# A change to a kernel

A Trainium2 kernel in raw Bass. Each change is traced through the code before it is run; then its result is given, and at the end why.

## The inputs

From the reference program:

~~~python
kernel_name = 'mk_seq_preln_d2_jaxref_r8_2044e9'
~~~

The reference program's inputs, by name, type and shape:

~~~text
L0_attn_hidden_states: float32 [8, 256, 128]
L0_attn_W_qkv: float32 [2048, 128]
L0_attn_conv_w: float32 [2048, 1, 4]
L0_attn_W_z: float32 [1024, 128]
L0_attn_W_b: float32 [16, 128]
L0_attn_W_a: float32 [16, 128]
L0_attn_dt_bias: float32 [16]
L0_attn_A_log: float32 [16]
L0_attn_norm_weight: float32 [64]
L0_attn_W_out: float32 [128, 1024]
L0_ffn_gate_w: float32 [8, 128]
L0_ffn_gate_b: float32 [8]
L0_ffn_w1: float32 [8, 128, 176]
L0_ffn_b1: float32 [8, 176]
L0_ffn_w3: float32 [8, 128, 176]
L0_ffn_b3: float32 [8, 176]
L0_ffn_w2: float32 [8, 176, 128]
L0_ffn_b2: float32 [8, 128]
L0_ffn_sw1: float32 [128, 176]
L0_ffn_sb1: float32 [176]
L0_ffn_sw3: float32 [128, 176]
L0_ffn_sb3: float32 [176]
L0_ffn_sw2: float32 [176, 128]
L0_ffn_sb2: float32 [128]
L1_attn_ln1_g: float32 [128]
L1_attn_ln1_b: float32 [128]
L1_attn_ln2_g: float32 [128]
L1_attn_ln2_b: float32 [128]
L1_attn_Wqkv: float32 [128, 384]
L1_attn_Wo: float32 [128, 128]
L1_attn_W1: float32 [128, 512]
L1_attn_b1: float32 [512]
L1_attn_W2: float32 [512, 128]
L1_attn_b2: float32 [128]
L1_ffn_shared_up: float32 [1, 128, 512]
L1_ffn_shared_down: float32 [1, 512, 128]
L1_ffn_routed_up: float32 [8, 128, 512]
L1_ffn_routed_down: float32 [8, 512, 128]
L1_ffn_router_w: float32 [128, 8]
~~~

## The kernel

This version passes the check below. Parts that the changes do not touch are left out, as marked.

~~~python
from contextlib import ExitStack
import numpy as np
import concourse.bass as bass
from concourse import mybir
F32 = mybir.dt.float32
BF16 = mybir.dt.bfloat16
ALU = mybir.AluOpType
ACT = mybir.ActivationFunctionType
X_AXIS = mybir.AxisListType.X
XY_AXIS = mybir.AxisListType.XY
P = 128
SEQS, SEQ = 8, 256
CH = SEQ // P
PAIRS, G = SEQS // 2, 2 * CH
KH, VH, DH = 8, 16, 64
QK_TILES, V_TILES = 4, 8
MIX = 2 * QK_TILES + V_TILES
NP = MIX // 2
TAPS = 4
BATCH = 4
NB = VH // BATCH
BLOCK = 32
QUADS = P // BLOCK
HEADS = CH * VH
E = 8
# ... lines 26 to 28 left out
AH, AD, AP = 16, 8, 32
AG = 4
HT1 = 4
NEG = -1e30
C_ID, C_UPTO, C_BEYOND = 0, 128, 256
C_COS = 384
C_SIN = C_COS + CH * 2 * AD
C_CAUSAL = C_SIN + CH * 2 * AD
C_RESET = C_CAUSAL + 128
C_END = C_RESET + G * E
ATANH = [1.0 / k for k in (15, 13, 11, 9, 7, 5, 3)]
A_MOST = 80.0
NORMS = ((0, G), (0, CH), (0, CH), (CH, G), (CH, G), (0, G), (0, G))
N_LN, N_HT, N_RT = len(NORMS), 4, 2
AV = 32
S_UNITS = tuple((sq, c, g0, AG if c == 0 else AG // 2) for sq in range(2) for c, g0 in ((0, 0), (1, 0), (1, 2)))
T_UNITS = tuple((sq, kc, g0, AG // 2 if kc == 0 else AG) for sq in range(2) for kc, g0 in ((0, 0), (0, 2), (1, 0)))
UNITS = len(S_UNITS)
N_UP = HT1 * (E + 2)
N_DOWN = E + 2
LEVEL32 = (7, 5)
LEVEL64 = (6, 7, 5, 6)
MERGE64 = (7, 5, 6, 7)
INV_STEPS = 2 * BLOCK - 2
PAIR_BANK = (0, 1, 2, 4, 3, 4, 3, 4)
KK_BANK = (2, 4)
BA_AT = 256
UP_ORDER = (*range(E, E + 4), *range(E), E + 4, E + 5)
AHEAD = 4
DOWN0 = (4, 0, 2, 4)
ARENA = 44032
AT_MIX, AT_REST = 11520, 13568
DVE_STEPS2 = 161
POOL_STEPS2 = 1
def constants():
    c = np.zeros((P, C_END), np.float32)
    i = np.arange(P)
    c[:, C_ID:C_ID + P] = np.eye(P)
    c[:, C_UPTO:C_UPTO + P] = i[:, None] <= i[None, :]
    c[:, C_BEYOND:C_BEYOND + P] = i[:, None] > i[None, :]
    inv_freq = np.float32(10000.0) ** (-(np.arange(0, AD, 2, dtype=np.float32) / np.float32(AD)))
    theta = np.arange(SEQ, dtype=np.float32)[:, None] * inv_freq[None, :].astype(np.float32)
    cos, sin = np.repeat(np.cos(theta), 2, 1), np.repeat(np.sin(theta), 2, 1)
    sin[:, 0::2] *= -1
    for j in range(CH):
        for q, scale in enumerate((AD ** -0.5, 1.0)):
            at = (j * 2 + q) * AD
            c[:, C_COS + at:C_COS + at + AD] = cos[j * P:(j + 1) * P] * scale
            c[:, C_SIN + at:C_SIN + at + AD] = sin[j * P:(j + 1) * P] * scale
    c[:, C_CAUSAL:C_CAUSAL + P] = np.where(i[None, :] > i[:, None], NEG, 0)
    c[:, C_RESET:] = 1
    c[:, C_RESET:C_END:E] = 0
    return c
class Steps:
    def __init__(self, engine, sem, seq, per_seq):
        self.engine, self.sem, self.seq, self.per_seq, self.n = engine, sem, seq, per_seq, 0
    def did(self, instruction):
        self.n += 1
        instruction.then_inc(self.sem, 1)
    def settle(self, but=0):
        if self.n > but:
            self.engine.wait_ge(self.sem, self.seq * self.per_seq + self.n - but)
def program(nc, t, out):
    with ExitStack() as ctx:
        def sb(name, shape, dt=F32):
            return ctx.enter_context(nc.sbuf_tensor(name, shape, dt))
        def sem(name):
            return ctx.enter_context(nc.semaphore(name))
# ... lines 97 to 119 left out
        m_rt = sb("m_rt", [P, E])
# ... lines 121 to 123 left out
        h_tok = sb("h_tok", [P, G, P])
# ... lines 125 to 128 left out
        arena = sb("arena", [P, ARENA])
        taken = {1: 0, 2: AT_REST}
        def carve(phase, shape, at=None):
            n = int(np.prod(shape))
            if at is None:
                at = taken[phase]
            taken[phase] = max(taken[phase], at + n)
            assert at + n <= ARENA
            names = "abcd"[:len(shape)]
            v = arena[:, at:at + n]
            if len(shape) == 1:
                return v
            return v.rearrange(f"p ({' '.join(names)}) -> p {' '.join(names)}", **dict(zip(names[1:], shape[1:])))
# ... lines 142 to 150 left out
        m_up = carve(1, [E + 1, HT1 * P], at=0)
        m_down = carve(1, [E + 1, HT1, P], at=(E + 1) * HT1 * P)
# ... lines 153 to 195 left out
        score = sb("score", [P, G, E])
# ... lines 197 to 199 left out
        is2 = sb("is2", [P, G, E])
        rank = sb("rank", [P, G, E])
        room = sb("room", [P, G])
        rw = sb("rw", [P, G, E + 1])
        rwT = sb("rwT", [P, G * P])
        hid0 = carve(2, [UP0, G * P])
        gate3 = [carve(2, [G * P]) for _ in range(4)]
        prod = [carve(2, [2, G * P]) for _ in range(2)]
# ... lines 208 to 216 left out
        pair_in = carve(2, [G, P])
        x2 = carve(2, [G, P])
        h0 = carve(2, [G, P])
        xp = carve(2, [G, P])
        hid1 = [carve(2, [HT1, G * P]) for _ in range(2)]
        act_pad = sb("act_pad", [P, 1])
        pool_pad = sb("pool_pad", [P, 3])
        hT0 = carve(2, [G * P])
        hT = carve(2, [G * P])
        v_aug = carve(2, [G, AH, AV])
        a_den = sb("a_den", [P, G, AH])
        ps = ctx.enter_context(nc.psum_tensor("ps", [P, 8, 512], F32))
        names = (
# ... lines 230 to 241 left out
            "up_psum gate_done prod_ready hid_ready down_psum "
            "v_pad qkv_psum rot_ready vaug_ready qkT_psum qT_ready s_scores a_shifted max_ready "
            "q2_psum q2_ready st_psum probs_ready av_psum oT_ready oturn_psum aout_ready aoT_psum aoT_ready wo_psum xp_ready h_pool "
            "mup_psum mgelu mdown_psum mlp_added mdown_used x_final x_stored "
        ).split()
        s = {n: sem(n) for n in names}
        block = ctx.enter_context(nc.Block())
        def after(engine, name, count):
            if count > 0:
                engine.wait_ge(s[name], count)
        def stages(it):
            return 0 <= it < SEQS, 0 <= it + 1 < SEQS, 0 <= it + 2 < SEQS
        def squared(i):
            return dm[i % 2][:, 0:VH // 2, :].rearrange("p h (a d) -> p (h a) d", d=DH)
        def hz_slot(i, c):
            return hz[:, (CH * i + c) % 3, :, :]
        def over_heads(ap, n):
            return ap.unsqueeze(1).to_broadcast([ap.shape[0], n, ap.shape[1]])
        def over_last(ap, n):
            return ap.unsqueeze(2).to_broadcast([ap.shape[0], ap.shape[1], n])
        def over_last3(ap, n):
            return ap.unsqueeze(3).to_broadcast([ap.shape[0], ap.shape[1], ap.shape[2], n])
        def tokens(dram, seq):
            return dram[bass.ds(seq, 1), :, :].rearrange("a (c p) d -> p (a c) d", p=P)
        def pair(dram, i):
            return dram[bass.ds(2 * i, 2), :, :].rearrange("a (c p) d -> p (a c) d", p=P)
        def conv_tile(f, m):
            return mix_qk[f % 2][:, m, :] if m < 2 * QK_TILES else mix_v[:, m - 2 * QK_TILES, :]
        def khead(k):
            return k % QK_TILES, DH * (k // QK_TILES)
        @block.sync
        def _(sp):
            sp.dma_start(con[:, :], t["consts"]).then_inc(s["consts_in"], 16)
            sp.dma_start(x_ln[:, :, :], tokens(t["x"], 0)).then_inc(s["ln_loaded"], 16)
            sp.dma_start(w_ba[:, :], t["w_ba"]).then_inc(s["w_a_in"], 16)
            sp.dma_start(w_mix, t["w_mix"]).then_inc(s["w_a_in"], 16)
            sp.dma_start(w_z, t["w_z"]).then_inc(s["w_a_in"], 16)
            sp.dma_start(w_out[:, :, :], t["w_out"]).then_inc(s["w_a_in"], 16)
            sp.dma_start(x_in[:, :, :], tokens(t["x"], 0)).then_inc(s["x_loaded"], 16)
            for it in range(-2, SEQS):
                has_i, has_n, has_f = stages(it)
                if has_f and it + 3 < SEQS:
                    sp.wait_ge(s["d_h_ready"], it + 3)
                    sp.dma_start(x_ln[:, :, :], tokens(t["x"], it + 3)).then_inc(s["ln_loaded"], 16)
                if has_i:
                    sp.wait_ge(s["x_updated"], CH * (it + 1))
                    sp.dma_start(tokens(out, it), x_res[:, :, :]).then_inc(s["x1_stored"], 16)
                    if it + 1 < SEQS:
                        sp.dma_start(x_in[:, :, :], tokens(t["x"], it + 1)).then_inc(s["x_loaded"], 16)
                if it + 2 == SEQS - 1:
                    sp.wait_ge(s["mix_psum"], NP * SEQS)
                    sp.dma_start(w1, t["w1"]).then_inc(s["w1_in"], 16)
                if it + 1 == SEQS - 1:
                    sp.wait_ge(s["b64_psum"], 4 * SEQS)
                    sp.wait_ge(s["um_blocks"], QUADS * SEQS)
                    sp.dma_start(a_wqkv, t["a_wqkv"]).then_inc(s["w_c_in"], 16)
                    sp.dma_start(a_wo, t["a_wo"]).then_inc(s["w_c_in"], 16)
                    sp.dma_start(a_w1, t["a_w1"]).then_inc(s["w_c_in"], 16)
                    sp.dma_start(a_w2, t["a_w2"]).then_inc(s["w_c_in"], 16)
                    sp.dma_start(m_up[:, 0, :], t["shared_up"][0, :, :]).then_inc(s["w_d_in"], 16)
                    sp.dma_start(m_up[:, 1:E + 1, :], t["routed_up"]).then_inc(s["w_d_in"], 16)
                    sp.dma_start(m_down[:, 0, :, :], t["shared_down"]).then_inc(s["m_down_in"], 16)
                    sp.dma_start(m_down[:, 1:E + 1, :, :], t["routed_down"]).then_inc(s["m_down_in"], 16)
            sp.wait_ge(s["x1_stored"], 16 * SEQS)
            sp.dma_start(pair_in[:, :, :], pair(out, 0)).then_inc(s["pair_loaded"], 16)
            with sp.Fori(0, PAIRS - 1) as it:
                sp.wait_ge(s["merged"], G * it + G)
                sp.dma_start(pair_in[:, :, :], pair(out, it + 1)).then_inc(s["pair_loaded"], 16)
                sp.wait_ge(s["x_final"], it + 2)
                sp.dma_start(pair(out, it), x2[:, :, :]).then_inc(s["x_stored"], 16)
            sp.wait_ge(s["x_final"], PAIRS + 1)
            sp.dma_start(pair(out, PAIRS - 1), x2[:, :, :]).then_inc(s["x_stored"], 16)
            sp.wait_ge(s["x_stored"], 16 * PAIRS + 1)
        @block.gpsimd
        def _(pool):
            for dst, name in ((w3[:, :], "w3"), (b1[:, :], "b1"), (b3[:, :], "b3"),
# ... lines 318 to 326 left out
            pool.dma_start(w2r[0:H1R, E, :], t["w2r"][0:H1R, E // 2, :]).then_inc(s["w_b_in"], 16)
            pool.dma_start(b2[0:E + 1, :], t["b2"]).then_inc(s["w_b_in"], 16)
            pool.memset(half_power[:, :], -0.5)
            pool.memset(pool_pad[:, 1:2], 0.0).then_inc(s["x_stored"], 1)
            pool.memset(pool_pad[:, 2:3], 0.0).then_inc(s["x_final"], 1)
            pool.memset(act_pad[:, :], 0.0).then_inc(s["act_step"], 1)
            pool.memset(rw[:, :, E:E + 1], 1.0)
            pool.memset(pool_pad[:, 0:1], 0.0).then_inc(s["setup_pool"], 1)
            pool.memset(um[:, :, :], 0.0).then_inc(s["setup_pool"], 1)
            pool.memset(tt[:, :, :], 0.0).then_inc(s["setup_pool"], 1)
# ... lines 337 to 341 left out
            def inverse_root_of_norm(f):
                pool.wait_ge(s["d_ln_var"], f + 1)
                pool.tensor_tensor(rstd[:, 0:CH], var_eps[:, 0:CH], half_power[:, 0:CH], ALU.pow)\
                    .then_inc(s["d_ln_rstd"], 1)
# ... lines 346 to 362 left out
            def root_of_squares(i, c):
                pool.wait_ge(s["o_var"], CH * i + c + 1)
                pool.tensor_tensor(o_rstd[:, :], ssq[:, :], half_power[:, 0:VH], ALU.pow).then_inc(s["o_rstd_ready"], 1)
# ... lines 366 to 383 left out
            def inverse_root(i, k):
                lo, hi = NORMS[k]
                pool.wait_ge(s["ln_var"], i * N_LN + k + 1)
                pool.tensor_tensor(rstd[:, lo:hi], var_eps[:, lo:hi], half_power[:, lo:hi], ALU.pow)\
                    .then_inc(s["ln_rstd"], 1)
            def pair_layers(it, more):
                me = Steps(pool, s["pool_step2"], it, POOL_STEPS2)
                for k in range(1, 6):
                    inverse_root(it, k)
                pool.wait_ge(s["xp_ready"], it + 1)
                me.did(pool.tensor_tensor(x2[:, :, :], x2[:, :, :], xp[:, :, :], ALU.add))
                me.settle()
                pool.tensor_tensor(x2[:, :, :], x2[:, :, :], over_heads(a_b2[:, :], G), ALU.add)\
                    .then_inc(s["h_pool"], 1)
                inverse_root(it, 6)
                pool.wait_ge(s["h_ready"], it * N_LN + 7)
                pool.tensor_tensor(x2[:, :, :], x2[:, :, :], h_tok[:, :, :], ALU.add).then_inc(s["h_pool"], 1)
                if more:
                    inverse_root(it + 1, 0)
                    assert me.n == POOL_STEPS2, ("POOL_STEPS2", me.n)
            inverse_root(0, 0)
            pool.memset(v_aug[:, :, :, AD:AV], 0.0).then_inc(s["v_pad"], 1)
            pool.wait_ge(s["v_pad"], 1)
            pool.memset(v_aug[:, :, :, AD:AD + 1], 1.0)
            with pool.Fori(0, PAIRS - 1) as it:
                pair_layers(it, True)
            pair_layers(PAIRS - 1, False)
        @block.scalar
        def _(act):
            act.dma_start(conv_w[:, :, :], t["conv_w"]).then_inc(s["small_in"], 16)
# ... lines 414 to 435 left out
            def decay_matrix(n, k):
                c, b = k // NB, k % NB
                if b == 0:
                    after(act, "o_psum", 4 * (n - 2) + 2 * (c + 1))
                    after(act, "o_var", CH * (n - 1))
                act.wait_ge(s["sum_psum"], CH * NB * n + k + 1)
                for h in range(BATCH):
                    v = BATCH * b + h
                    ins = act.activation(dm[n % 2][:, BATCH * k + h, :], ps[:, k % 2, h * P:(h + 1) * P], ACT.Exp,
                                         bias=log_beta[n % 2][:, c, v:v + 1])
                ins.then_inc(s["dm_ready"], 1)
# ... lines 447 to 547 left out
            def turned_heads(i, c, j):
                act.wait_ge(s["hzT_psum"], 4 * i + 2 * c + j + 1)
                if c == 0:
                    act.wait_ge(s["r_ready"], 2 * (i + 1))
                else:
                    act.wait_ge(s["y_psum"], CH * i + 1)
                act.activation(hzT[:, 4 * j:4 * (j + 1), :], ps[:, (6 if c == 0 else 5 + j), :].rearrange("p (a b) -> p a b", b=P),
                               ACT.Copy).then_inc(s["hzT_ready"], 1)
# ... lines 556 to 641 left out
                    turned_heads(i, 1, 1)
                if has_f:
                    decay_matrix(f, 3)
            def turned_first(i):
                act.wait_ge(s["hT_psum"], i * N_HT + 1)
                act.activation(hT0, ps[:, 7, :], ACT.Copy).then_inc(s["hT_ready"], 1)
            def pair_layers(it, more):
                def transpose_out(k, gb=None):
                    act.wait_ge(s["hT_psum"], it * N_HT + k + 1)
                    src = ps[:, 7, :]
                    if gb is None:
                        act.activation(hT, src, ACT.Copy).then_inc(s["hT_ready"], 1)
                    else:
                        act.activation(hT, src, ACT.Identity, bias=ln_gb[:, 2 * gb + 1:2 * gb + 2],
                                       scale=ln_gb[:, 2 * gb:2 * gb + 1]).then_inc(s["hT_ready"], 1)
                def load_table(function):
                    act.wait_ge(s["act_step"], it * 2 + (1 if function == ACT.Exp else 2))
                    act.activation(act_pad[:, :], act_pad[:, :], function).then_inc(s["act_step"], 1)
                def router(k):
                    act.wait_ge(s["shift_ready"], it * N_RT + k + 1)
                    act.activation(rexp[:, :, :], logit[:, :, :], ACT.Exp).then_inc(s["rexp_done"], 1)
                router(0)
                act.wait_ge(s["w_b_in"], 16 * 10)
# ... lines 665 to 670 left out
                        act.wait_ge(s["prod_ready"], it * UP0 + k + 1)
                        act.activation(hid0[:, i - 1:i + 1, :], prod[(k // 2) % 2], ACT.Silu)\
                            .then_inc(s["hid_ready"], 1)
                load_table(ACT.Exp)
                transpose_out(1, gb=0)
                for c in range(G):
                    act.wait_ge(s["qkv_psum"], it * G + c + 1)
# ... lines 678 to 702 left out
                act.wait_ge(s["aoT_psum"], it + 1)
                act.activation(a_outT, ps[:, 4, :], ACT.Copy).then_inc(s["aoT_ready"], 1)
                load_table(ACT.Gelu)
                transpose_out(2, gb=1)
                for i in range(HT1):
                    act.wait_ge(s["mup_psum"], it * N_UP + i + 1)
                    act.activation(hid1[0][:, i, :], ps[:, i, :], ACT.Gelu, bias=a_b1[:, i:i + 1])\
                        .then_inc(s["mgelu"], 1)
                transpose_out(3)
                router(1)
                for e in range(E + 1):
                    for i in range(HT1):
                        act.wait_ge(s["mup_psum"], it * N_UP + HT1 * (e + 1) + i + 1)
                        act.activation(hid1[e % 2][:, i, :], ps[:, i, :], ACT.Gelu).then_inc(s["mgelu"], 1)
                    if more and e == AHEAD + 1:
                        turned_first(it + 1)
            turned_first(0)
            with act.Fori(0, PAIRS - 1) as it:
                pair_layers(it, True)
            pair_layers(PAIRS - 1, False)
        @block.tensor
        def _(pe):
            pe.wait_ge(s["consts_in"], 16)
# ... lines 726 to 1047 left out
            def turn_first(i):
                pe.wait_ge(s["h_ready"], i * N_LN + 1)
                for c in range(G):
                    mm = pe.transpose(ps[:, 7, c * P:(c + 1) * P], h_tok[:, c, :], ident)
                mm.then_inc(s["hT_psum"], 1)
            def pair_layers(it, more):
                def turn_tokens(k, src, ln):
                    pe.wait_ge(s["h_ready"], it * N_LN + ln + 1)
                    for c in range(G):
                        mm = pe.transpose(ps[:, 7, c * P:(c + 1) * P], src[:, c, :], ident)
                    mm.then_inc(s["hT_psum"], 1)
                    pe.wait_ge(s["hT_ready"], it * N_HT + k + 1)
                def route(src, w):
                    for c in range(G):
                        mm = pe.matmul(ps[:, 6, E * c:E * (c + 1)], src[:, c * P:(c + 1) * P], w, start=True, stop=True)
                    mm.then_inc(s["lg_psum"], 1)
# ... lines 1064 to 1067 left out
                for k, i in enumerate(UP_ORDER):
                    if k >= 3:
                        pe.wait_ge(s["prod_ready"], it * UP0 + k - 2)
                    if k == 2:
                        pe.wait_ge(s["x_final"], it + 1)
                    for j, w in enumerate((w1, w3)):
                        mm = pe.matmul(ps[:, 2 * (k % 3) + j, :], w[:, i * P:(i + 1) * P], hT0, start=True, stop=True)
                    mm.then_inc(s["up_psum"], 1)
# ... lines 1076 to 1080 left out
                for c in range(G):
# ... lines 1082 to 1096 left out
                    pe.matmul(o, hid0[:, E + 4, cs], w2[:, E, :], start=True, stop=False)
                    pe.matmul(o, hid0[:, E + 5, cs], w2r[:, E, :], start=False, stop=False)
                    pe.matmul(o, rwT[:, cs], b2[:, :], start=False, stop=True).then_inc(s["down_psum"], 1)
                turn_tokens(1, h_tok, 4)
                pe.wait_ge(s["w_c_in"], 16 * 9)
                for c in range(G):
                    pe.matmul(ps[:, c, 0:3 * P], hT[:, c * P:(c + 1) * P], a_wqkv, start=True, stop=True)\
                        .then_inc(s["qkv_psum"], 1)
                def turn_qk(c):
                    pe.wait_ge(s["rot_ready"], it * G + c + 1)
                    if c >= 2:
                        pe.wait_ge(s["qT_ready"], (it * G + c - 1) * 2)
                    for q in range(2):
                        for g in range(AG):
                            mm = pe.transpose(ps[:, 4 + 2 * (c % 2) + q, g * P:(g + 1) * P],
                                              qk_tok[:, c, q, AG * g:AG * (g + 1), :].rearrange("p h d -> p (h d)"),
# ... lines 1113 to 1210 left out
                    mm = pe.matmul(ps[:, 0, c * P:(c + 1) * P], a_outT[:, c * P:(c + 1) * P], a_wo,
                                   start=True, stop=True)
                mm.then_inc(s["wo_psum"], 1)
                turn_tokens(2, h_tok, 5)
                for i in range(HT1):
                    pe.matmul(ps[:, i, :], a_w1[:, i * P:(i + 1) * P], hT, start=True, stop=True)\
                        .then_inc(s["mup_psum"], 1)
                pe.wait_ge(s["mgelu"], it * N_UP + HT1)
                for c in range(G):
                    for i in range(HT1):
                        mm = pe.matmul(ps[:, 4, c * P:(c + 1) * P], hid1[0][:, i, c * P:(c + 1) * P], a_w2[:, i, :],
                                       start=(i == 0), stop=(i == HT1 - 1))
                mm.then_inc(s["mdown_psum"], 1)
                turn_tokens(3, h_tok, 6)
                pe.wait_ge(s["w_d_in"], 16 * 3)
                pe.wait_ge(s["m_down_in"], 16 * 2)
                route(hT, m_rt[:, :])
                def up(e):
                    for i in range(HT1):
                        if e >= 1:
                            pe.wait_ge(s["mgelu"], it * N_UP + HT1 * e + i + 1)
                        pe.matmul(ps[:, i, :], m_up[:, e, i * P:(i + 1) * P], hT, start=True, stop=True)\
                            .then_inc(s["mup_psum"], 1)
                def down(e):
                    pe.wait_ge(s["mgelu"], it * N_UP + HT1 * (e + 2))
                    if e >= 2:
                        pe.wait_ge(s["mdown_used"], it * E + e - 1)
                    for c in range(G):
                        for i in range(HT1):
                            mm = pe.matmul(ps[:, 4 + e % 2, c * P:(c + 1) * P], hid1[e % 2][:, i, c * P:(c + 1) * P],
                                           m_down[:, e, i, :], start=(i == 0), stop=(i == HT1 - 1))
                    mm.then_inc(s["mdown_psum"], 1)
                up(0)
                for e in range(E + 1):
                    if e < E:
                        up(e + 1)
                    down(e)
                    if more and e == AHEAD:
                        turn_first(it + 1)
            turn_first(0)
            with pe.Fori(0, PAIRS - 1) as it:
                pair_layers(it, True)
            pair_layers(PAIRS - 1, False)
        @block.vector
        def _(dve):
            dve.wait_ge(s["consts_in"], 16)
# ... lines 1257 to 1266 left out
            def norm_before(me, src, chunks, prefix):
                lo, hi = chunks
                for c in range(lo, hi):
                    me.did(dve.bn_stats(stats[:, c, :], src[:, c, :]))
                me.settle()
                dve.memset(pad[:, :], 0.0)
                for c in range(lo, hi):
                    me.did(dve.bn_aggr(mv[:, c, :], stats[:, c, :]))
                me.settle()
                dve.tensor_scalar(var_eps[:, lo:hi], mv[:, lo:hi, 1], 1e-5, None, ALU.add).then_inc(s[prefix + "ln_var"], 1)
            def norm_after(me, src, dst, chunks, prefix, count):
                dve.wait_ge(s[prefix + "ln_rstd"], count)
                for c in range(*chunks):
                    ins = dve.tensor_scalar(dst[:, c, :], src[:, c, :], mv[:, c, 0:1], rstd[:, c:c + 1],
                                            ALU.subtract, ALU.mult)
                    if c < chunks[1] - 1:
                        me.did(ins)
                ins.then_inc(s[prefix + "h_ready"], 1)
# ... lines 1285 to 1380 left out
            def g16(i, hs):
                return over_last(ends[i % 2][:, 0, hs], DH)
            def halves(bank):
                return ps[:, bank, :].rearrange("p (h d) -> p h d", d=DH)
# ... lines 1385 to 1495 left out
            def first_norm(me, i, part):
                if part == 0:
                    dve.wait_ge(s["pair_loaded"], 16 * i + 16)
                    norm_before(me, pair_in, NORMS[0], "")
                else:
                    norm_after(me, pair_in, h_tok, NORMS[0], "", i * N_LN + 1)
            def pair_layers(it, more):
                me = Steps(dve, s["dve_step2"], it, DVE_STEPS2)
                def norm(k, src, dst):
                    norm_before(me, src, NORMS[k], "")
                    norm_after(me, src, dst, NORMS[k], "", it * N_LN + k + 1)
                def route(k, with_bias):
                    dve.wait_ge(s["lg_psum"], it * N_RT + k + 1)
                    lg = ps[:, 6, 0:G * E].rearrange("p (c e) -> p c e", c=G)
                    me.did(dve.tensor_reduce(rmax[:, :], lg, X_AXIS, ALU.max))
                    me.settle()
                    dve.tensor_tensor(logit[:, :, :], lg, over_last(rmax[:, :], E), ALU.subtract)\
                        .then_inc(s["shift_ready"], 1)
                    dve.wait_ge(s["rexp_done"], it * N_RT + k + 1)
                    me.did(dve.tensor_reduce(rsum[:, :], rexp[:, :, :], X_AXIS, ALU.add))
                    me.settle()
                    me.did(dve.reciprocal(rsum[:, :], rsum[:, :]))
                    me.settle()
                    me.did(dve.tensor_tensor(score[:, :, :], rexp[:, :, :], over_last(rsum[:, :], E), ALU.mult))
                    me.settle()
                    chosen = score
                    if with_bias:
                        me.did(dve.tensor_tensor(biased[:, :, :], score[:, :, :], over_heads(gate_b[:, :], G), ALU.add))
                        me.settle()
                        chosen = biased
                    dve.memset(pad[:, :], 0.0)
                    for c in range(G):
                        me.did(dve.max(top[:, c, :], chosen[:, c, :]))
                    me.settle()
                    second = top[:, :, 1:2].to_broadcast([P, G, E])
                    me.did(dve.tensor_tensor(over2[:, :, :], chosen[:, :, :], second, ALU.is_gt))
                    me.did(dve.tensor_tensor(is2[:, :, :], chosen[:, :, :], second, ALU.is_equal))
                    me.settle()
                    me.did(dve.tensor_tensor_scan(rank[:, :, :].rearrange("p c e -> p (c e)"), reset,
                                                  is2[:, :, :].rearrange("p c e -> p (c e)"), 0.0, ALU.mult, ALU.add))
                    me.did(dve.tensor_reduce(room[:, :], over2[:, :, :], X_AXIS, ALU.add))
                    me.settle()
                    me.did(dve.tensor_scalar(room[:, :], room[:, :], -1.0, 2.0, ALU.mult, ALU.add))
                    me.settle()
                    me.did(dve.tensor_tensor(rank[:, :, :], rank[:, :, :], over_last(room[:, :], E), ALU.is_le))
                    me.settle()
                    me.did(dve.tensor_tensor(is2[:, :, :], is2[:, :, :], rank[:, :, :], ALU.mult))
                    me.settle()
                    me.did(dve.tensor_tensor(is2[:, :, :], is2[:, :, :], over2[:, :, :], ALU.add))
                    me.settle()
                    dve.tensor_tensor(rw[:, :, 0:E], score[:, :, :], is2[:, :, :], ALU.mult).then_inc(s["rw_ready"], 1)
                dve.wait_ge(s["w_b_in"], 16 * 10)
                route(0, True)
                for k, i in enumerate(UP_ORDER):
# ... lines 1550 to 1554 left out
                dve.wait_ge(s["rwT_psum"], it + 1)
                dve.tensor_copy(rwT[0:E + 1, :], ps[0:E + 1, 6, :]).then_inc(s["rwT_ready"], 1)
                dve.wait_ge(s["rw_ready"], it * N_RT + 1)
                dve.wait_ge(s["x_stored"], 16 * it + 1)
                for half in range(2):
                    chunks = range(CH * half, CH * (half + 1))
                    for c in chunks:
# ... lines 1562 to 1574 left out
                    norm(k, x2, h0)
                    dve.wait_ge(s["h_ready"], it * N_LN + k + 1)
                    norm(k + 1, h0, h_tok)
                dve.memset(qk_tok[:, :, 1, :, AD:AD + 1], 1.0)
                for c in range(G):
                    dve.wait_ge(s["vaug_ready"], it * G + c + 1)
                    qk = ps[:, c, 0:2 * P].rearrange("p (q h d) -> p q h d", q=2, d=AD)
# ... lines 1582 to 1616 left out
                    .then_inc(s["xp_ready"], 1)
                dve.wait_ge(s["xp_ready"], it + 1)
                norm(5, xp, h_tok)
                dve.wait_ge(s["h_pool"], it * 2 + 1)
                dve.wait_ge(s["mdown_psum"], it * N_DOWN + 1)
                dve.tensor_tensor(x2[:, :, :], ps[:, 4, :].rearrange("p (c d) -> p c d", c=G), x2[:, :, :], ALU.add)\
                    .then_inc(s["mlp_added"], 1)
                dve.wait_ge(s["mlp_added"], it + 1)
                norm(6, x2, h_tok)
                route(1, False)
                dve.wait_ge(s["rw_ready"], it * N_RT + 2)
                dve.wait_ge(s["h_pool"], it * 2 + 2)
                for e in range(E + 1):
                    dve.wait_ge(s["mdown_psum"], it * N_DOWN + 2 + e)
                    if e > 0:
                        dve.wait_ge(s["mdown_used"], it * E + e)
                    if more and e == AHEAD - 2:
                        first_norm(me, it + 1, 0)
                    if more and e == AHEAD - 1:
                        first_norm(me, it + 1, 1)
                    if e == 0:
                        dve.tensor_tensor(x2[:, :, :], ps[:, 4, :].rearrange("p (c d) -> p c d", c=G), x2[:, :, :], ALU.add)\
                            .then_inc(s["mdown_used"], 1)
                        continue
                    for c in range(G):
                        ins = dve.scalar_tensor_tensor(x2[:, c, :], ps[:, 4 + e % 2, c * P:(c + 1) * P],
                                                       rw[:, c, e - 1:e], x2[:, c, :], ALU.mult, ALU.add)
                        if c < G - 1:
                            me.did(ins)
                    ins.then_inc(s["mdown_used" if e < E else "x_final"], 1)
                if more:
                    assert me.n == DVE_STEPS2, ("DVE_STEPS2", me.n)
            first_norm(me, 0, 0)
            first_norm(me, 0, 1)
            with dve.Fori(0, PAIRS - 1) as it:
                pair_layers(it, True)
            pair_layers(PAIRS - 1, False)
def hidden_tiles(routed, shared):
    w = np.zeros((P, UP0, P), routed.dtype)
    w[:, 0:E] = routed[:, :, :P].transpose(1, 0, 2)
    w[:, E:E + 4, 0:H1R] = routed[0::2, :, P:].transpose(1, 0, 2)
    w[:, E:E + 4, DH:DH + H1R] = routed[1::2, :, P:].transpose(1, 0, 2)
    w[:, E + 4] = shared[:, :P]
    w[:, E + 5, 0:H1R] = shared[:, P:]
    return w.reshape(P, UP0 * P)
# ... lines 1662 to 1705 left out
def kernel(**inputs):
# ... lines 1707 to 1710 left out
    for name, v in layouts(inputs).items():
        v = np.ascontiguousarray(v)
        arrays[f"in_{name}"] = v
        t[name] = nc.dram_tensor(f"in_{name}", v.shape, mybir.dt.from_np(v.dtype), kind="ExternalInput").ap()
    out = nc.dram_tensor("out_x", (SEQS, SEQ, P), F32, kind="ExternalOutput").ap()
# ... lines 1716 to 1719 left out
~~~

## The check

Each version is built for the chip and then run in the instruction-level simulator with its race detector on. The run must end, and the outputs must be finite and agree with the reference within bounds. A version can fail by a data race, a semaphore race, a deadlock, NaN or inf, wrong values, a read of memory that it has not written, or a refusal by the build. The simulator fills memory that was never written with NaN and refuses most reads of bytes that still belong to an earlier tile.

## Change 1, to the kernel above

~~~diff
--- before.py
+++ after.py
@@ -44,8 +44,11 @@
 S_UNITS = tuple((sq, c, g0, AG if c == 0 else AG // 2) for sq in range(2) for c, g0 in ((0, 0), (1, 0), (1, 2)))
 T_UNITS = tuple((sq, kc, g0, AG // 2 if kc == 0 else AG) for sq in range(2) for kc, g0 in ((0, 0), (0, 2), (1, 0)))
 UNITS = len(S_UNITS)
-N_UP = HT1 * (E + 2)
-N_DOWN = E + 2
+EXPERTS = E + 1
+UP_BANKS = (0, 1, 2, 3)
+LATE_BANKS = ((0, 1, 0, 1), (1, 2, 3, 5))
+LATE_DOWN = (6, 6, 5)
+LATE = (EXPERTS - 3, EXPERTS - 2, EXPERTS - 1)
 LEVEL32 = (7, 5)
 LEVEL64 = (6, 7, 5, 6)
 MERGE64 = (7, 5, 6, 7)
@@ -58,8 +61,6 @@
 DOWN0 = (4, 0, 2, 4)
 ARENA = 44032
 AT_MIX, AT_REST = 11520, 13568
-DVE_STEPS2 = 161
-POOL_STEPS2 = 1
 def constants():
     c = np.zeros((P, C_END), np.float32)
     i = np.arange(P)
@@ -201,6 +202,7 @@
         rank = sb("rank", [P, G, E])
         room = sb("room", [P, G])
         rw = sb("rw", [P, G, E + 1])
+        gates = sb("gates", [P, G, E])
         rwT = sb("rwT", [P, G * P])
         hid0 = carve(2, [UP0, G * P])
         gate3 = [carve(2, [G * P]) for _ in range(4)]
@@ -223,6 +225,8 @@
         pool_pad = sb("pool_pad", [P, 3])
         hT0 = carve(2, [G * P])
         hT = carve(2, [G * P])
+        hT_m = carve(2, [G * P])
+        x_m = carve(2, [G, P])
         v_aug = carve(2, [G, AH, AV])
         a_den = sb("a_den", [P, G, AH])
         ps = ctx.enter_context(nc.psum_tensor("ps", [P, 8, 512], F32))
@@ -242,7 +246,7 @@
             "up_psum gate_done prod_ready hid_ready down_psum "
             "v_pad qkv_psum rot_ready vaug_ready qkT_psum qT_ready s_scores a_shifted max_ready "
             "q2_psum q2_ready st_psum probs_ready av_psum oT_ready oturn_psum aout_ready aoT_psum aoT_ready wo_psum xp_ready h_pool "
-            "mup_psum mgelu mdown_psum mlp_added mdown_used x_final x_stored "
+            "fup_psum fgelu fdown_psum mup_psum mgelu mdown_psum mlp_added mdown_used x_stored "
         ).split()
         s = {n: sem(n) for n in names}
         block = ctx.enter_context(nc.Block())
@@ -304,14 +308,16 @@
                     sp.dma_start(m_down[:, 1:E + 1, :, :], t["routed_down"]).then_inc(s["m_down_in"], 16)
             sp.wait_ge(s["x1_stored"], 16 * SEQS)
             sp.dma_start(pair_in[:, :, :], pair(out, 0)).then_inc(s["pair_loaded"], 16)
-            with sp.Fori(0, PAIRS - 1) as it:
-                sp.wait_ge(s["merged"], G * it + G)
-                sp.dma_start(pair_in[:, :, :], pair(out, it + 1)).then_inc(s["pair_loaded"], 16)
-                sp.wait_ge(s["x_final"], it + 2)
-                sp.dma_start(pair(out, it), x2[:, :, :]).then_inc(s["x_stored"], 16)
-            sp.wait_ge(s["x_final"], PAIRS + 1)
-            sp.dma_start(pair(out, PAIRS - 1), x2[:, :, :]).then_inc(s["x_stored"], 16)
-            sp.wait_ge(s["x_stored"], 16 * PAIRS + 1)
+            for it in range(PAIRS):
+                if it + 1 < PAIRS:
+                    sp.wait_ge(s["merged"], G * it + G)
+                    sp.dma_start(pair_in[:, :, :], pair(out, it + 1)).then_inc(s["pair_loaded"], 16)
+                if it > 0:
+                    sp.wait_ge(s["mdown_used"], EXPERTS * it)
+                    sp.dma_start(pair(out, it - 1), x_m[:, :, :]).then_inc(s["x_stored"], 16)
+            sp.wait_ge(s["mdown_used"], EXPERTS * PAIRS)
+            sp.dma_start(pair(out, PAIRS - 1), x_m[:, :, :]).then_inc(s["x_stored"], 16)
+            sp.wait_ge(s["x_stored"], 16 * PAIRS)
         @block.gpsimd
         def _(pool):
             for dst, name in ((w3[:, :], "w3"), (b1[:, :], "b1"), (b3[:, :], "b3"),
@@ -327,8 +333,6 @@
             pool.dma_start(w2r[0:H1R, E, :], t["w2r"][0:H1R, E // 2, :]).then_inc(s["w_b_in"], 16)
             pool.dma_start(b2[0:E + 1, :], t["b2"]).then_inc(s["w_b_in"], 16)
             pool.memset(half_power[:, :], -0.5)
-            pool.memset(pool_pad[:, 1:2], 0.0).then_inc(s["x_stored"], 1)
-            pool.memset(pool_pad[:, 2:3], 0.0).then_inc(s["x_final"], 1)
             pool.memset(act_pad[:, :], 0.0).then_inc(s["act_step"], 1)
             pool.memset(rw[:, :, E:E + 1], 1.0)
             pool.memset(pool_pad[:, 0:1], 0.0).then_inc(s["setup_pool"], 1)
@@ -386,8 +390,8 @@
                 pool.wait_ge(s["ln_var"], i * N_LN + k + 1)
                 pool.tensor_tensor(rstd[:, lo:hi], var_eps[:, lo:hi], half_power[:, lo:hi], ALU.pow)\
                     .then_inc(s["ln_rstd"], 1)
+            me = Steps(pool, s["pool_step2"], 0, 0)
             def pair_layers(it, more):
-                me = Steps(pool, s["pool_step2"], it, POOL_STEPS2)
                 for k in range(1, 6):
                     inverse_root(it, k)
                 pool.wait_ge(s["xp_ready"], it + 1)
@@ -400,14 +404,12 @@
                 pool.tensor_tensor(x2[:, :, :], x2[:, :, :], h_tok[:, :, :], ALU.add).then_inc(s["h_pool"], 1)
                 if more:
                     inverse_root(it + 1, 0)
-                    assert me.n == POOL_STEPS2, ("POOL_STEPS2", me.n)
             inverse_root(0, 0)
             pool.memset(v_aug[:, :, :, AD:AV], 0.0).then_inc(s["v_pad"], 1)
             pool.wait_ge(s["v_pad"], 1)
             pool.memset(v_aug[:, :, :, AD:AD + 1], 1.0)
-            with pool.Fori(0, PAIRS - 1) as it:
-                pair_layers(it, True)
-            pair_layers(PAIRS - 1, False)
+            for it in range(PAIRS):
+                pair_layers(it, it + 1 < PAIRS)
         @block.scalar
         def _(act):
             act.dma_start(conv_w[:, :, :], t["conv_w"]).then_inc(s["small_in"], 16)
@@ -642,6 +644,7 @@
                     turned_heads(i, 1, 1)
                 if has_f:
                     decay_matrix(f, 3)
+            tables = [1]
             def turned_first(i):
                 act.wait_ge(s["hT_psum"], i * N_HT + 1)
                 act.activation(hT0, ps[:, 7, :], ACT.Copy).then_inc(s["hT_ready"], 1)
@@ -650,13 +653,19 @@
                     act.wait_ge(s["hT_psum"], it * N_HT + k + 1)
                     src = ps[:, 7, :]
                     if gb is None:
-                        act.activation(hT, src, ACT.Copy).then_inc(s["hT_ready"], 1)
+                        act.activation(hT_m, src, ACT.Copy).then_inc(s["hT_ready"], 1)
                     else:
                         act.activation(hT, src, ACT.Identity, bias=ln_gb[:, 2 * gb + 1:2 * gb + 2],
                                        scale=ln_gb[:, 2 * gb:2 * gb + 1]).then_inc(s["hT_ready"], 1)
                 def load_table(function):
-                    act.wait_ge(s["act_step"], it * 2 + (1 if function == ACT.Exp else 2))
+                    act.wait_ge(s["act_step"], tables[0])
                     act.activation(act_pad[:, :], act_pad[:, :], function).then_inc(s["act_step"], 1)
+                    tables[0] += 1
+                def hidden(p, e, banks):
+                    q = EXPERTS * p + e
+                    for i in range(HT1):
+                        act.wait_ge(s["mup_psum"], HT1 * q + i + 1)
+                        act.activation(hid1[min(e, E - 1) % 2][:, i, :], ps[:, banks[i], :], ACT.Gelu).then_inc(s["mgelu"], 1)
                 def router(k):
                     act.wait_ge(s["shift_ready"], it * N_RT + k + 1)
                     act.activation(rexp[:, :, :], logit[:, :, :], ACT.Exp).then_inc(s["rexp_done"], 1)
@@ -671,6 +680,9 @@
                         act.wait_ge(s["prod_ready"], it * UP0 + k + 1)
                         act.activation(hid0[:, i - 1:i + 1, :], prod[(k // 2) % 2], ACT.Silu)\
                             .then_inc(s["hid_ready"], 1)
+                if it > 0:
+                    load_table(ACT.Gelu)
+                    hidden(it - 1, LATE[0], LATE_BANKS[0])
                 load_table(ACT.Exp)
                 transpose_out(1, gb=0)
                 for c in range(G):
@@ -703,23 +715,24 @@
                 act.wait_ge(s["aoT_psum"], it + 1)
                 act.activation(a_outT, ps[:, 4, :], ACT.Copy).then_inc(s["aoT_ready"], 1)
                 load_table(ACT.Gelu)
+                if it > 0:
+                    hidden(it - 1, LATE[1], LATE_BANKS[1])
                 transpose_out(2, gb=1)
                 for i in range(HT1):
-                    act.wait_ge(s["mup_psum"], it * N_UP + i + 1)
+                    act.wait_ge(s["fup_psum"], it * HT1 + i + 1)
                     act.activation(hid1[0][:, i, :], ps[:, i, :], ACT.Gelu, bias=a_b1[:, i:i + 1])\
-                        .then_inc(s["mgelu"], 1)
+                        .then_inc(s["fgelu"], 1)
+                if it > 0:
+                    hidden(it - 1, LATE[2], UP_BANKS)
                 transpose_out(3)
                 router(1)
-                for e in range(E + 1):
-                    for i in range(HT1):
-                        act.wait_ge(s["mup_psum"], it * N_UP + HT1 * (e + 1) + i + 1)
-                        act.activation(hid1[e % 2][:, i, :], ps[:, i, :], ACT.Gelu).then_inc(s["mgelu"], 1)
+                for e in range(LATE[0] if more else EXPERTS):
+                    hidden(it, e, UP_BANKS)
                     if more and e == AHEAD + 1:
                         turned_first(it + 1)
             turned_first(0)
-            with act.Fori(0, PAIRS - 1) as it:
-                pair_layers(it, True)
-            pair_layers(PAIRS - 1, False)
+            for it in range(PAIRS):
+                pair_layers(it, it + 1 < PAIRS)
         @block.tensor
         def _(pe):
             pe.wait_ge(s["consts_in"], 16)
@@ -1068,8 +1081,8 @@
                 for k, i in enumerate(UP_ORDER):
                     if k >= 3:
                         pe.wait_ge(s["prod_ready"], it * UP0 + k - 2)
-                    if k == 2:
-                        pe.wait_ge(s["x_final"], it + 1)
+                    if k == 2 and it > 0:
+                        pe.wait_ge(s["mdown_used"], EXPERTS * (it - 1) + LATE[0])
                     for j, w in enumerate((w1, w3)):
                         mm = pe.matmul(ps[:, 2 * (k % 3) + j, :], w[:, i * P:(i + 1) * P], hT0, start=True, stop=True)
                     mm.then_inc(s["up_psum"], 1)
@@ -1097,6 +1110,29 @@
                     pe.matmul(o, hid0[:, E + 4, cs], w2[:, E, :], start=True, stop=False)
                     pe.matmul(o, hid0[:, E + 5, cs], w2r[:, E, :], start=False, stop=False)
                     pe.matmul(o, rwT[:, cs], b2[:, :], start=False, stop=True).then_inc(s["down_psum"], 1)
+                def up(p, e, banks):
+                    q = EXPERTS * p + e
+                    for i in range(HT1):
+                        if banks[i] in banks[:i]:
+                            pe.wait_ge(s["mgelu"], HT1 * q + i - 1)
+                        elif 1 <= e < LATE[0] or (e >= 1 and not more and p == it):
+                            pe.wait_ge(s["mgelu"], HT1 * (q - 1) + i + 1)
+                        pe.matmul(ps[:, banks[i], :], m_up[:, e, i * P:(i + 1) * P], hT_m, start=True, stop=True)\
+                            .then_inc(s["mup_psum"], 1)
+                def down(p, e, bank):
+                    q = EXPERTS * p + e
+                    pe.wait_ge(s["mgelu"], HT1 * (q + 1))
+                    after(pe, "mdown_used", q - 1)
+                    for c in range(G):
+                        for i in range(HT1):
+                            mm = pe.matmul(ps[:, bank, c * P:(c + 1) * P], hid1[min(e, E - 1) % 2][:, i, c * P:(c + 1) * P],
+                                           m_down[:, e, i, :], start=(i == 0), stop=(i == HT1 - 1))
+                    mm.then_inc(s["mdown_psum"], 1)
+                if it > 0:
+                    pe.wait_ge(s["merged"], it * G + 2)
+                    up(it - 1, LATE[0], LATE_BANKS[0])
+                    pe.wait_ge(s["merged"], it * G + G)
+                    down(it - 1, LATE[0], LATE_DOWN[0])
                 turn_tokens(1, h_tok, 4)
                 pe.wait_ge(s["w_c_in"], 16 * 9)
                 for c in range(G):
@@ -1106,6 +1142,8 @@
                     pe.wait_ge(s["rot_ready"], it * G + c + 1)
                     if c >= 2:
                         pe.wait_ge(s["qT_ready"], (it * G + c - 1) * 2)
+                    if c == 1 and it > 0:
+                        pe.wait_ge(s["mdown_used"], EXPERTS * (it - 1) + LATE[0] + 1)
                     for q in range(2):
                         for g in range(AG):
                             mm = pe.transpose(ps[:, 4 + 2 * (c % 2) + q, g * P:(g + 1) * P],
@@ -1211,46 +1249,37 @@
                     mm = pe.matmul(ps[:, 0, c * P:(c + 1) * P], a_outT[:, c * P:(c + 1) * P], a_wo,
                                    start=True, stop=True)
                 mm.then_inc(s["wo_psum"], 1)
+                if it > 0:
+                    up(it - 1, LATE[1], LATE_BANKS[1])
+                    down(it - 1, LATE[1], LATE_DOWN[1])
                 turn_tokens(2, h_tok, 5)
                 for i in range(HT1):
                     pe.matmul(ps[:, i, :], a_w1[:, i * P:(i + 1) * P], hT, start=True, stop=True)\
-                        .then_inc(s["mup_psum"], 1)
-                pe.wait_ge(s["mgelu"], it * N_UP + HT1)
+                        .then_inc(s["fup_psum"], 1)
+                pe.wait_ge(s["fgelu"], (it + 1) * HT1)
                 for c in range(G):
                     for i in range(HT1):
                         mm = pe.matmul(ps[:, 4, c * P:(c + 1) * P], hid1[0][:, i, c * P:(c + 1) * P], a_w2[:, i, :],
                                        start=(i == 0), stop=(i == HT1 - 1))
-                mm.then_inc(s["mdown_psum"], 1)
-                turn_tokens(3, h_tok, 6)
+                mm.then_inc(s["fdown_psum"], 1)
                 pe.wait_ge(s["w_d_in"], 16 * 3)
                 pe.wait_ge(s["m_down_in"], 16 * 2)
-                route(hT, m_rt[:, :])
-                def up(e):
-                    for i in range(HT1):
-                        if e >= 1:
-                            pe.wait_ge(s["mgelu"], it * N_UP + HT1 * e + i + 1)
-                        pe.matmul(ps[:, i, :], m_up[:, e, i * P:(i + 1) * P], hT, start=True, stop=True)\
-                            .then_inc(s["mup_psum"], 1)
-                def down(e):
-                    pe.wait_ge(s["mgelu"], it * N_UP + HT1 * (e + 2))
-                    if e >= 2:
-                        pe.wait_ge(s["mdown_used"], it * E + e - 1)
-                    for c in range(G):
-                        for i in range(HT1):
-                            mm = pe.matmul(ps[:, 4 + e % 2, c * P:(c + 1) * P], hid1[e % 2][:, i, c * P:(c + 1) * P],
-                                           m_down[:, e, i, :], start=(i == 0), stop=(i == HT1 - 1))
-                    mm.then_inc(s["mdown_psum"], 1)
-                up(0)
-                for e in range(E + 1):
-                    if e < E:
-                        up(e + 1)
-                    down(e)
+                if it > 0:
+                    up(it - 1, LATE[2], UP_BANKS)
+                    down(it - 1, LATE[2], LATE_DOWN[2])
+                turn_tokens(3, h_tok, 6)
+                route(hT_m, m_rt[:, :])
+                up(it, 0, UP_BANKS)
+                here = LATE[0] if more else EXPERTS
+                for e in range(here):
+                    if e + 1 < here:
+                        up(it, e + 1, UP_BANKS)
+                    down(it, e, 4 + e % 2)
                     if more and e == AHEAD:
                         turn_first(it + 1)
             turn_first(0)
-            with pe.Fori(0, PAIRS - 1) as it:
-                pair_layers(it, True)
-            pair_layers(PAIRS - 1, False)
+            for it in range(PAIRS):
+                pair_layers(it, it + 1 < PAIRS)
         @block.vector
         def _(dve):
             dve.wait_ge(s["consts_in"], 16)
@@ -1499,8 +1528,24 @@
                     norm_before(me, pair_in, NORMS[0], "")
                 else:
                     norm_after(me, pair_in, h_tok, NORMS[0], "", i * N_LN + 1)
+            me2 = Steps(dve, s["dve_step2"], 0, 0)
             def pair_layers(it, more):
-                me = Steps(dve, s["dve_step2"], it, DVE_STEPS2)
+                me = me2
+                def accumulate(p, e, bank):
+                    q = EXPERTS * p + e
+                    dve.wait_ge(s["mdown_psum"], q + 1)
+                    after(dve, "mdown_used", q)
+                    if e == 0:
+                        after(dve, "x_stored", 16 * p)
+                        dve.tensor_tensor(x_m[:, :, :], ps[:, bank, :].rearrange("p (c d) -> p c d", c=G), x2[:, :, :], ALU.add)\
+                            .then_inc(s["mdown_used"], 1)
+                        return
+                    for c in range(G):
+                        ins = dve.scalar_tensor_tensor(x_m[:, c, :], ps[:, bank, c * P:(c + 1) * P],
+                                                       gates[:, c, e - 1:e], x_m[:, c, :], ALU.mult, ALU.add)
+                        if c < G - 1:
+                            me.did(ins)
+                    ins.then_inc(s["mdown_used"], 1)
                 def norm(k, src, dst):
                     norm_before(me, src, NORMS[k], "")
                     norm_after(me, src, dst, NORMS[k], "", it * N_LN + k + 1)
@@ -1543,7 +1588,8 @@
                     me.settle()
                     me.did(dve.tensor_tensor(is2[:, :, :], is2[:, :, :], over2[:, :, :], ALU.add))
                     me.settle()
-                    dve.tensor_tensor(rw[:, :, 0:E], score[:, :, :], is2[:, :, :], ALU.mult).then_inc(s["rw_ready"], 1)
+                    chosen_weights = rw[:, :, 0:E] if k == 0 else gates[:, :, :]
+                    dve.tensor_tensor(chosen_weights, score[:, :, :], is2[:, :, :], ALU.mult).then_inc(s["rw_ready"], 1)
                 dve.wait_ge(s["w_b_in"], 16 * 10)
                 route(0, True)
                 for k, i in enumerate(UP_ORDER):
@@ -1555,7 +1601,7 @@
                 dve.wait_ge(s["rwT_psum"], it + 1)
                 dve.tensor_copy(rwT[0:E + 1, :], ps[0:E + 1, 6, :]).then_inc(s["rwT_ready"], 1)
                 dve.wait_ge(s["rw_ready"], it * N_RT + 1)
-                dve.wait_ge(s["x_stored"], 16 * it + 1)
+                after(dve, "mdown_used", EXPERTS * (it - 1) + 1)
                 for half in range(2):
                     chunks = range(CH * half, CH * (half + 1))
                     for c in chunks:
@@ -1575,6 +1621,8 @@
                     norm(k, x2, h0)
                     dve.wait_ge(s["h_ready"], it * N_LN + k + 1)
                     norm(k + 1, h0, h_tok)
+                if it > 0:
+                    accumulate(it - 1, LATE[0], LATE_DOWN[0])
                 dve.memset(qk_tok[:, :, 1, :, AD:AD + 1], 1.0)
                 for c in range(G):
                     dve.wait_ge(s["vaug_ready"], it * G + c + 1)
@@ -1617,40 +1665,29 @@
                     .then_inc(s["xp_ready"], 1)
                 dve.wait_ge(s["xp_ready"], it + 1)
                 norm(5, xp, h_tok)
+                if it > 0:
+                    accumulate(it - 1, LATE[1], LATE_DOWN[1])
                 dve.wait_ge(s["h_pool"], it * 2 + 1)
-                dve.wait_ge(s["mdown_psum"], it * N_DOWN + 1)
+                dve.wait_ge(s["fdown_psum"], it + 1)
                 dve.tensor_tensor(x2[:, :, :], ps[:, 4, :].rearrange("p (c d) -> p c d", c=G), x2[:, :, :], ALU.add)\
                     .then_inc(s["mlp_added"], 1)
                 dve.wait_ge(s["mlp_added"], it + 1)
                 norm(6, x2, h_tok)
+                if it > 0:
+                    accumulate(it - 1, LATE[2], LATE_DOWN[2])
                 route(1, False)
                 dve.wait_ge(s["rw_ready"], it * N_RT + 2)
                 dve.wait_ge(s["h_pool"], it * 2 + 2)
-                for e in range(E + 1):
-                    dve.wait_ge(s["mdown_psum"], it * N_DOWN + 2 + e)
-                    if e > 0:
-                        dve.wait_ge(s["mdown_used"], it * E + e)
+                for e in range(LATE[0] if more else EXPERTS):
                     if more and e == AHEAD - 2:
                         first_norm(me, it + 1, 0)
                     if more and e == AHEAD - 1:
                         first_norm(me, it + 1, 1)
-                    if e == 0:
-                        dve.tensor_tensor(x2[:, :, :], ps[:, 4, :].rearrange("p (c d) -> p c d", c=G), x2[:, :, :], ALU.add)\
-                            .then_inc(s["mdown_used"], 1)
-                        continue
-                    for c in range(G):
-                        ins = dve.scalar_tensor_tensor(x2[:, c, :], ps[:, 4 + e % 2, c * P:(c + 1) * P],
-                                                       rw[:, c, e - 1:e], x2[:, c, :], ALU.mult, ALU.add)
-                        if c < G - 1:
-                            me.did(ins)
-                    ins.then_inc(s["mdown_used" if e < E else "x_final"], 1)
-                if more:
-                    assert me.n == DVE_STEPS2, ("DVE_STEPS2", me.n)
-            first_norm(me, 0, 0)
-            first_norm(me, 0, 1)
-            with dve.Fori(0, PAIRS - 1) as it:
-                pair_layers(it, True)
-            pair_layers(PAIRS - 1, False)
+                    accumulate(it, e, 4 + e % 2)
+            first_norm(me2, 0, 0)
+            first_norm(me2, 0, 1)
+            for it in range(PAIRS):
+                pair_layers(it, it + 1 < PAIRS)
 def hidden_tiles(routed, shared):
     w = np.zeros((P, UP0, P), routed.dtype)
     w[:, 0:E] = routed[:, :, :P].transpose(1, 0, 2)
~~~

### Trace

1. Hunks in order.
- Constants: `N_UP`, `N_DOWN` and the step counts go; `EXPERTS` = 9, `LATE` = (6, 7, 8), `LATE_BANKS`, `LATE_DOWN` = (6, 6, 5) come.
- New buffers `gates`, `hT_m`, `x_m`; new semaphores `fup_psum`, `fgelu`, `fdown_psum`; `x_final` goes.
- Sync: unrolled; stores `x_m` after `mdown_used` ≥ 9·it.
- Pool: two seeding memsets go; one running `Steps`; unrolled.
- Scalar: `tables` counter, `hT_m`, `hidden` writing `hid1[min(e, E - 1) % 2]`, three late calls.
- Tensor: the k == 2 wait; new `up`/`down`; late experts at three places; `route(hT_m, ...)`.
- Vector: `accumulate` into `x_m`, `gates`, the `x_stored` wait replaced, three late calls.

2. Space. The arena is 44032 × 4 = 176128 bytes and unchanged; `hT_m` and `x_m` take 1024 more elements of it, `gates` 128 bytes outside. Some of the other carves are left out, so no total can be formed.

3. Counts. With q = 9p + e, issue order per pair is experts 0..5, then 6, 7, 8 during the next pair, then the next pair's 0. `mup_psum` and `mgelu` rise 4 per expert, `mdown_psum` and `mdown_used` 1, all in q order. The last pair runs all 9 itself, so `mdown_used` ends at 36 = `EXPERTS * PAIRS`. `x_stored` ends at 64 = `16 * PAIRS`. `tables` starts at 1, matching the Pool increment of `act_step`. The counts agree.

4. Which slot of `hid1` does each expert use? `min(e, 7) % 2` gives 0,1,0,1,0,1,0,1,1 for e = 0..8. Experts 7 and 8 both use `hid1[1]`. In the late position the feed-forward block owns `hid1[0]`, so slot 1 for expert 8 avoids it. Is expert 7's read finished there? PE issues `down(it-1, 7)`, then the `a_w1` and `a_w2` matmuls, then `up(it-1, 8)`. Scalar's `hidden(it-1, 8)` waits for `mup_psum` ≥ 4q+i+1, raised by a matmul later than `down(7)`. The Trainium skill's page "TensorE: Matmul & The Clock Gate" states that matmuls start and end in program order, so that increment implies `down(7)` has ended. Closed for pairs 0..2.

5. The same two experts in the last pair, it = 3, `more` False, `here` = 9. The loop is `up(it, e + 1, UP_BANKS)` then `down(it, e, 4 + e % 2)`. PE order at e = 7: `up(3, 8)`, then `down(3, 7)`.
- `up(3, 8)`: q = 35, tile i waits `mgelu` ≥ 4·34+i+1 = 137..140, raises `mup_psum` to 141..144.
- Scalar `hidden(3, 8)`, i = 0: waits `mup_psum` ≥ 141, then writes `hid1[1][:, 0, :]`.
- `down(3, 7)`: q = 34, waits `mgelu` ≥ 140 and `mdown_used` ≥ 33, then reads `hid1[1][:, i, c*P:(c+1)*P]` for all i and c.
The Scalar write depends only on `up(3, 8)`, which comes before `down(3, 7)` on PE. `hidden` holds no wait on `mdown_psum`. Scalar reaches that write straight after raising `mgelu` to 140, since 141 was unlocked at `mgelu` 137; that is the moment `down(3, 7)` becomes free to start. Write and read of `hid1[1]` have no order in either direction. For e ≤ 7 the alternation closes this: `hidden(e)` follows `up(e)`, which follows `down(e-2)`, the last reader of the slot. With `e % 2` expert 8 took slot 0, last read by `down(6)`, ahead of `up(8)`. The `min` breaks that, and the missing order stands on every schedule.

6. Can the run stop earlier, at the first late expert? it = 1: PE waits `merged` ≥ 6, runs `up(0, 6)` into banks (0, 1, 0, 1). Tiles 2 and 3 wait `mgelu` ≥ 4·6+i−1 = 25, 26, the reads of tiles 0 and 1; right. Scalar runs `hidden(0, 6)` after its Silu block, with no later dependency. `DOWN0` = (4, 0, 2, 4) puts bank 0 at chunk 1, and `merged` ≥ 6 covers chunks 0 and 1; bank 6 is written after `merged` ≥ 8. The lines that raise `merged` and pick `o` are left out. Vector's `accumulate(0, 6)` follows norms that need Pool only in the printed lines, so no cycle shows.

7. Bank 6 after that. `accumulate(0, 6, 6)` raises `mdown_used` to 7; `turn_qk(1)` writes banks 6, 7 and waits ≥ 9·0+6+1 = 7. Right. `qkv` into banks 0, 1 follows `down(6)`, which waited `mgelu` ≥ 28, so Scalar has left them.

8. Late expert 7, banks (1, 2, 3, 5), no waits in `up`. Bank 0 holds `a_wo` output and bank 4 the `a_outT` source, and neither is in the set. The earlier readers of 1, 2, 3, 5, 6 are in attention lines that are left out. The following `a_w1` matmuls into 0..3 come after `down(7)`, which waited for all four Gelus. `hid1[1]` was last read by `down(5)`, far earlier on PE.

9. Late expert 8. `up` into 0..3 follows `fgelu` ≥ 4(it+1). `down` into bank 5 waits `mgelu` ≥ 36 and `mdown_used` ≥ 7; bank 5's last reader was `hidden(7)`. `route` writes bank 6, which `accumulate(7, 6)` read; PE first waits `h_ready` from `norm(6)`, later on Vector. That pair rests on Vector's in-order queue: the `h_ready` increment of `norm(6)` is on an instruction after all four chunk instructions, so it covers them.

10. `hT_m` and `gates`. `transpose_out(3)` rewrites `hT_m` after `hT_psum`, raised by transposes issued after `up(it-1, 8)`, its last reader. First read follows the `hT_ready` wait. `gates` is written in `route(1)` and read after `rw_ready` ≥ 2it+2; the previous pair's last read, `accumulate(8)`, is on the same engine before several settled steps.

11. `x_m` and `x2`. The store of pair it−1 waits `mdown_used` ≥ 9·it; `accumulate(it, 0)` waits `x_stored` ≥ 16·it before overwriting. One store is in flight at a time. Sync issues the `pair_in` load first, needing only `merged`, so no cycle. `x2` is rewritten after `mdown_used` ≥ 9(it−1)+1, its last Vector read. Each operand of `accumulate` has one PSUM input, which is legal. The k == 2 wait, ≥ 9(it−1)+6, frees banks 4 and 5.

12. Weighing. The arena margin and the attention-phase bank readers are unseen, so an earlier failure is possible but not shown. The one fault certain from printed lines is step 5: in the last pair Scalar's Gelu for expert 8 writes `hid1[1]` unordered against the matmuls of `down(3, 7)`. Wrong values would follow, but the race detector should stop the run there first.

Verdict before the run: it fails with a data race (chance of passing: 3 in 100).

### Result

The version failed with a data race.

~~~text
RaceCondition: Single-core race (core 0)
WRITE(arena) without proper synchronization with prior op READ(arena) which is PE instruction #5953, but this WRITE is only synchronized with PE instructions through #5949.
Prior Instruction I-10391 :  PE Matmult wait:S[mdown_used]>=33 out=[dt.float32@ps_set+2560:[[4096, 128], [1, 128]]] in=[dt.float32@arena_set+8192:[[44032, 128], [1, 128]], dt.float32@arena_set+36608:[[44032, 128], [1, 128]]] start_tensor_calc=True stop_tensor_calc=False tile_size=(128, 128) tile_position=(0, 0) 
Current Instruction I-3111 : ACT Activation wait:S[mup_psum]>=141 out=[dt.float32@arena_set+36608:[[44032, 128], [1, 512]]] in=[dt.float32@ps_set:[[4096, 128], [1, 512]], 0, 1, 0] func=ActivationFunctionType.Gelu  update:S[mgelu]++1
~~~

## Trying a fix

Step 5. The prior Matmult, with `mdown_used` >= 33, is tile 0 of `down(3, 7)` reading `arena` +36608; the current Activation, with `mup_psum` >= 141, is `hidden(3, 8)` writing that tile. Expert 8 needs the other slot in both the writer and the reader.

~~~diff
--- before.py
+++ after.py
@@ -666,5 +666,5 @@
                     for i in range(HT1):
                         act.wait_ge(s["mup_psum"], HT1 * q + i + 1)
-                        act.activation(hid1[min(e, E - 1) % 2][:, i, :], ps[:, banks[i], :], ACT.Gelu).then_inc(s["mgelu"], 1)
+                        act.activation(hid1[e % 2][:, i, :], ps[:, banks[i], :], ACT.Gelu).then_inc(s["mgelu"], 1)
                 def router(k):
                     act.wait_ge(s["shift_ready"], it * N_RT + k + 1)
@@ -1126,5 +1126,5 @@
                     for c in range(G):
                         for i in range(HT1):
-                            mm = pe.matmul(ps[:, bank, c * P:(c + 1) * P], hid1[min(e, E - 1) % 2][:, i, c * P:(c + 1) * P],
+                            mm = pe.matmul(ps[:, bank, c * P:(c + 1) * P], hid1[e % 2][:, i, c * P:(c + 1) * P],
                                            m_down[:, e, i, :], start=(i == 0), stop=(i == HT1 - 1))
                     mm.then_inc(s["mdown_psum"], 1)
~~~

In the last pair `hidden(3, 8)` then writes slot 0, whose last reader `down(3, 6)` precedes `up(3, 8)`. The new risk is late expert 8 sharing slot 0 with the feed-forward block; its `up` follows the `a_w2` matmuls, and the next expert 0 has its `up` after `down(it - 1, 8)`. Counts and space stay unchanged. The run already got to the last pair, so only its tail is untested. Chance of passing: 93 in 100.

The patched version passed the check.

The run confirms that `e % 2` removes the race; the patched version was not run on a chip. The patch cures the fault with no added wait. It gives up only the separate slot for late expert 8. The forecast's "so only its tail is untested" is false: late expert 8's move to slot 0 in pairs 0 to 2 was new as well. The two edits were tested only together.

## Why change 1 failed

The deciding rule comes from the code: `hidden` has no wait on `mdown_psum`, so a slot is safe only if its last reader precedes the `up` matmul on PE. The original `hid1[e % 2]` had that by alternation. A chip would be exposed too (not run): the Trainium skill's page "Trainium Architecture — The Big Picture" states that engines run in parallel and are ordered only by semaphores.

The trace in hindsight. The trace's verdict was right, and step 5 decided it. Step 4's reason for slot 1 turned out not to be needed: late expert 8 can use slot 0, because its `up` follows the feed-forward reads on PE. The patched version changes only the slot choice, so in the simulator its pass settles the open doubts: the arena margin of step 2 and the unseen `merged` and attention lines of steps 6 and 8. That settles nothing about the chip. Steps 2, 6 and 8 rested on left-out lines, and step 6 took the meaning of `DOWN0` from its values alone. The trace named no second fault, and the run showed none.

To carry over. When a double-buffer slot index stops alternating to suit one position in a pipelined schedule, trace every other path that uses the same index, the last trip included. Check that the slot's previous reader is ordered before the next writer: by a wait on that reader, or, as here between matmuls, because the reader comes on its engine before the instruction whose semaphore releases the writer.
